# A change to a kernel

A Trainium2 kernel in raw Bass. Each change is traced through the code before it is run; then its result is given, and at the end why.

## The kernel

This version passes the check below. Parts that the changes do not touch are left out, as marked.

~~~python
from contextlib import ExitStack
import concourse.bass as bass
from concourse import mybir
F32 = mybir.dt.float32
F32R = mybir.dt.float32r
ACT = mybir.ActivationFunctionType
ALU = mybir.AluOpType
AX_X = mybir.AxisListType.X
P = 128
T = 512
HI, LO = 0, 1
XK_KHI, XK_KLO, XK_ROWS = 8, 9, 10
# ... lines 13 to 16 left out
        self.B, _, self.D = x.shape
# ... lines 18 to 22 left out
        self.ST = T // P
# ... lines 24 to 26 left out
def split_matmul(pe, out, lhs_hi, lhs_lo, rhs_hi, rhs_lo, start, stop):
    pe.matmul(out, lhs_hi, rhs_hi, start=start, stop=False)
    pe.matmul(out, lhs_hi, rhs_lo, start=False, stop=False)
    return pe.matmul(out, lhs_lo, rhs_hi, start=False, stop=stop)
def split_matmuls(pe, out, lhs, rhs):
    n = len(lhs)
    for k in range(n):
        last = split_matmul(pe, out, *lhs[k], *rhs[k], k == 0, k == n - 1)
    return last
def free_semaphores(nc, sems):
    nc.clear_and_free_semaphores(sems)
    nc.all_engine_barrier()
def layer_norm(dve, chain, n0, src, dst, stats, mv, sc, var_ok, std_ok, std_count, done):
    tiles = src.shape[1]
    for s in range(tiles):
        dve.bn_stats(stats[:, s], src[:, s]).then_inc(chain, 1)
    for s in range(tiles):
        dve.wait_ge(chain, n0 + s + 1)
        dve.bn_aggr(mv[:, s], stats[:, s]).then_inc(chain, 1)
    n = n0 + 2 * tiles
    dve.wait_ge(chain, n)
    dve.tensor_scalar(sc[:, 0], mv[:, :, 1], EPS, None, ALU.add).then_inc(var_ok, 1)
    dve.wait_ge(std_ok, std_count)
    dve.reciprocal(sc[:, 2], sc[:, 1]).then_inc(chain, 1)
    dve.wait_ge(chain, n + 1)
    dve.tensor_tensor(sc[:, 3], sc[:, 0], sc[:, 2], ALU.mult).then_inc(chain, 1)
    dve.wait_ge(chain, n + 2)
    dve.tensor_tensor(sc[:, 4], sc[:, 1], sc[:, 3], ALU.add).then_inc(chain, 1)
    dve.wait_ge(chain, n + 3)
    dve.tensor_scalar(sc[:, 3], sc[:, 4], 0.5, None, ALU.mult).then_inc(chain, 1)
    dve.wait_ge(chain, n + 4)
    dve.reciprocal(sc[:, 5], sc[:, 3]).then_inc(chain, 1)
    dve.wait_ge(chain, n + 5)
    for s in range(tiles):
        done(dve.tensor_scalar(dst[:, s], src[:, s], mv[:, s, 0:1], sc[:, 5, s:s + 1], ALU.subtract, ALU.mult))
    return n + 5
def prepare(nc, dm, g, x, ctx_in, Wq, Wk, Wv, Wo, in_proj, conv_w, conv_b, xproj, dtproj, dt_b, a_log, d_skip, scr):
    B, KT, ST, CT, N, R, H, HD = dm.B, dm.KT, dm.ST, dm.CT, dm.N, dm.R, dm.H, dm.HD
    with ExitStack() as ctx:
        sb = lambda n, s, d=F32: ctx.enter_context(nc.sbuf_tensor(n, s, d))
        ps = lambda n: ctx.enter_context(nc.psum_tensor(n, [P, T], F32))
# ... lines 68 to 83 left out
        wo_in = sb("wo_in", [P, H // B, dm.D])
        wo_sp = sb("wo_sp", [P, H // B, 2, dm.D], F32R)
        x_nat = sb("x_nat", [P, ST, T])
        xn = sb("xn", [P, ST, T])
        stats = sb("stats", [P, ST, 6])
        mv = sb("mv", [P, ST, 2])
# ... lines 90 to 96 stand in the diff
        acc = sb("acc", [P, KT, T])
        u = sb("u", [P, KT, T])
        u_kept = sb("u_kept", [P, KT, T])
        wraw, wi_nat = u_kept[:, :, 0:HD * 2], u_kept[:, :, T - dm.C:]
# ... lines 101 to 105 left out
        mam = sb("mam", [P, 3, KT, T])
        tpx = [ps("tpx0"), ps("tpx1")]
        cps, kps, vps, mps = ps("cps"), ps("kps"), ps("vps"), ps("mps")
        xps = [ps("xps0"), ps("xps1")]
# ... lines 110 to 120 stand in the diff
        wo_v = scr.wo.rearrange("(b h) p two f -> b p h two f", b=B)
        wq_v = scr.wq.rearrange("h p two k c -> k two p h c")
        @block.sync
        def _(sp):
            sp.sem_inc(xk_st, 16)
            sp.sem_inc(v_st, 16)
            sp.sem_inc(mam_st, 64)
            sp.sem_inc(bc_st, 32)
            sp.sem_inc(wq_st, 32)
            sp.dma_start(x_nat[:], x[0].rearrange("(s p) f -> p s f", p=P)).then_inc(x_in, 16)
# ... lines 131 to 141 left out
            sp.sem_inc(wo_st, 16)
            sp.sem_inc(kt_st, 16)
            def weights(f):
                sp.wait_ge(wq_st, f * 32 + 32)
                sp.dma_start(wq_in[:], Wq.rearrange("(k p) n -> k p n", p=P)[f]).then_inc(wq_ld, 16)
                sp.wait_ge(wo_st, f * 16 + 16)
                sp.dma_start(wo_in[:], Wo.rearrange("(b h p) f -> b p h f", p=P, b=B)[f]).then_inc(wo_ld, 16)
            def body(g_, f):
                if f == 0:
                    weights(0)
                if f is not None and f + 1 < B:
# ... lines 153 to 155 left out
                    sp.dma_start(x_nat[:], x[f + 1].rearrange("(s p) f -> p s f", p=P)).then_inc(x_in, 16)
                if g_ is not None:
                    sp.wait_ge(xd_ok, g_ + 1)
                    for two in range(2):
                        sp.dma_start(bc_v[g_, two], xdbl[R + two * N:R + (two + 1) * N, :]).then_inc(bc_st, 16)
                if f is not None:
# ... lines 162 to 165 left out
                    sp.dma_start(wq_v[f, LO], wq_lo[:].bitcast(F32).rearrange("p (h c) -> p h c", c=HD))\
                        .then_inc(wq_st, 16)
                    sp.wait_ge(wo_l, f + 1)
                    sp.dma_start(wo_v[f], wo_sp[:].bitcast(F32)).then_inc(wo_st, 16)
                    sp.wait_ge(xk_lo, f * 4 + 4 + 2)
# ... lines 171 to 178 stand in the diff
                    for e in range(KT):
                        sp.wait_ge(dtu_ok, g_ * 4 + e + 1 + 4)
                        sp.wait_ge(y0_ok, g_ * 4 + e + 1 + 4)
                        sp.dma_start(scr.mam[g_, :, :, e], mam[:, :, e]).then_inc(mam_st, 16)
# ... lines 183 to 185 left out
            sp.wait_ge(wo_st, 16 * B + 16)
            sp.wait_ge(mam_st, 64 * B + 64)
            sp.wait_ge(xk_st, 16 * B + 16)
            sp.wait_ge(kt_st, 16 * B + 16)
            sp.wait_ge(v_st, 16 * B + 16)
            sp.wait_ge(bc_st, 32 * B + 32)
        def correct(eng, g_, e):
            eng.wait_ge(lmin, g_ * 4 + e + 1)
            eng.tensor_tensor(ew[:, e], ea[:, e], ew[:, e], ALU.subtract).then_inc(cor_ok, 1)
        def sum_dt(eng, g_, e):
            eng.wait_ge(r_ok, g_ * 4 + e + 1 + 4)
            eng.wait_ge(cor_ok, g_ * 4 + e + 1 + 4)
            eng.wait_ge(mam_st, g_ * 64 + 64)
            eng.tensor_tensor(mam[:, DT, e], vraw[:, e], ew[:, e], ALU.add).then_inc(dt_ok, 1)
# ... lines 200 to 205 left out
        def _(pool):
            pool.sem_inc(cor_ok, 4)
            pool.sem_inc(dt_ok, 4)
            pool.sem_inc(dtu_ok, 4)
# ... lines 210 to 214 left out
            def body(g_, f):
                if f is not None:
                    pool.wait_ge(wq_h, f + 1)
                    pool.tensor_tensor(wq_lo[:], wq_in[:], wq_hi[:].bitcast(F32), ALU.subtract).then_inc(wq_l, 1)
                    pool.wait_ge(wo_h, f + 1)
                    pool.tensor_tensor(wo_sp[:, :, LO], wo_in[:], wo_sp[:, :, HI].bitcast(F32), ALU.subtract)\
                        .then_inc(wo_l, 1)
# ... lines 222 to 230 left out
            def times_u(g_, e):
                pool.wait_ge(dt_ok, g_ * 4 + e + 1 + 4)
                pool.wait_ge(kept, g_ * 4 + e + 1 + 4)
                pool.tensor_tensor(mam[:, DTU, e], mam[:, DT, e], u_kept[:, e], ALU.mult).then_inc(dtu_ok, 1)
            batches(pool, body)
        @block.scalar
        def _(act):
# ... lines 238 to 240 left out
            act.sem_inc(v_sb, 1)
            act.sem_inc(y0_ok, 4)
            act.wait_ge(w_tp, 1)
            act.copy(wi_t[:, 0], tpx[0][:]).then_inc(w_sb, 1)
            act.wait_ge(w_tp, 2)
            act.copy(wi_t[:, 1], tpx[1][:]).then_inc(w_sb, 1)
            act.wait_ge(w_tp, 3)
            act.copy(xp_t[:], cps[:, 0:KT * (R + 2 * N)]).then_inc(w_sb, 1)
            act.wait_ge(w_tp, 4)
            act.copy(dp_t[:], kps[0:R, :]).then_inc(w_sb, 1)
            act.wait_ge(w_in, 160)
            act.activation(alog[:], alog[:], ACT.Exp).then_inc(a_ok, 1)
            def body(g_, f):
                if f is not None:
                    for k in range(CT):
                        act.wait_ge(c_ps, f * 2 + k + 1)
                        act.copy(c_t[:, k], cps[:]).then_inc(ct_ok, 1)
                    act.wait_ge(var_ok, f + 1)
                    act.activation(sc[:, 1], sc[:, 0], ACT.Sqrt).then_inc(std_ok, 1)
                    for e in range(KT):
                        act.wait_ge(x_ps, f * 4 + e + 1)
                        act.wait_ge(conv, f * 16 + 13 + e)
                        act.copy(x_pad[:, e, 3:3 + T], xps[e % 2][:]).then_inc(xpad_ok, 1)
                if g_ is not None:
                    act.wait_ge(m_ps, g_ * 5 + 1 + 5)
                    act.wait_ge(bc_st, g_ * 32 + 32)
                    act.copy(xdbl[:], mps[0:R + 2 * N, :]).then_inc(xd_ok, 1)
                if f is not None:
                    act.wait_ge(wo_ld, f * 16 + 16)
                    act.wait_ge(wo_st, f * 16 + 16)
                    act.copy(wo_sp[:, :, HI], wo_in[:]).then_inc(wo_h, 1)
                    for k in range(KT):
                        if k == 0:
                            act.wait_ge(xk_st, f * 16 + 16)
                        act.wait_ge(tpx_ps, f * 4 + k + 1 + 4)
                        act.copy(xk[:, k], tpx[k % 2][:]).then_inc(xk_hi, 1)
                    for e in range(KT):
                        if e == 0:
                            act.wait_ge(m_ps, f * 5 + 1)
                        act.wait_ge(kept, f * 4 + e + 1)
                        act.wait_ge(conv, f * 16 + 12 + e + 1 + 16)
                        act.activation(u[:, e], acc[:, e], ACT.Silu).then_inc(u_ok, 1)
                if g_ is not None:
                    for e in range(KT):
                        act.wait_ge(av, g_ * 4 + e + 1)
                        act.activation(ea[:, e], ea[:, e], ACT.Exp).then_inc(e_ok, 1)
                    for e in range(KT):
                        act.wait_ge(e_ok, g_ * 4 + e + 1)
                        act.wait_ge(r_ok, g_ * 4 + e + 1)
                        act.activation(el[:, e], ea[:, e], ACT.Ln, bias=1.0).then_inc(l_ok, 1)
                if f is not None:
                    act.wait_ge(k_ps, f + 1)
                    act.wait_ge(kt_st, f * 16 + 16)
                    act.copy(xk[:, XK_KHI], kps[:]).then_inc(k_hi, 1)
                    act.wait_ge(v_ps, f * 2 + 1)
# ... lines 296 to 302 stand in the diff
                        act.wait_ge(kept, g_ * 4 + e + 1 + 4)
                        act.activation(mam[:, Y0, e], u_kept[:, e], ACT.Copy, scale=dsk[:, e:e + 1]).then_inc(y0_ok, 1)
            batches(act, body)
        @block.vector
        def _(dve):
            dve.sem_inc(xk_lo, 2)
            dve.sem_inc(k_lo, 1)
            dve.sem_inc(conv, 16)
# ... lines 311 to 316 stand in the diff
            dve.wait_ge(w_spl, 2)
            dve.tensor_tensor(wk_sp[:, LO], wraw[:, :, 0:HD], wk_sp[:, HI].bitcast(F32), ALU.subtract).then_inc(w_spl, 1)
            dve.tensor_tensor(wv_sp[:, LO], wraw[:, :, HD:2 * HD], wv_sp[:, HI].bitcast(F32),
                              ALU.subtract).then_inc(w_spl, 1)
            dve.wait_ge(a_ok, 1)
            dve.tensor_scalar(g.a_neg[:].rearrange("p n k -> p k n"), alog[:], -1.0, None, ALU.mult).then_inc(a_ok, 1)
            dve.wait_ge(zpad, 1)
            def convolve(f, j):
                for e in range(KT):
                    if j == 0:
                        dve.wait_ge(xpad_ok, f * 4 + e + 1 + 2)
                        dve.wait_ge(u_ok, f * 4 + e + 1)
                        ins = dve.tensor_scalar(acc[:, e], x_pad[:, e, 3:3 + T], cw[:, e, 3:4], cb[:, e:e + 1],
                                                ALU.mult, ALU.add)
                    else:
                        dve.wait_ge(conv, f * 16 + (j - 1) * 4 + e + 1 + 16)
                        ins = dve.scalar_tensor_tensor(acc[:, e], x_pad[:, e, 3 - j:3 - j + T],
                                                       cw[:, e, 3 - j:4 - j], acc[:, e], ALU.mult, ALU.add)
                    ins.then_inc(conv, 1)
            def x_low(f, k):
                dve.wait_ge(xk_hi, f * 4 + k + 1)
                dve.tensor_tensor(xk[:, 4 + k], tpx[k % 2][:], xk[:, k].bitcast(F32), ALU.subtract).then_inc(xk_lo, 1)
            def dt_raw(g_, e):
                dve.wait_ge(m_ps, g_ * 5 + e + 2 + 5)
                dve.wait_ge(dt_ok, g_ * 4 + e + 1)
                dve.tensor_scalar(vraw[:, e], dps[e % 2][:], db[:, e:e + 1], None, ALU.add).then_inc(dv, 1)
            def body(g_, f):
                if f is not None:
                    dve.wait_ge(x_in, f * 16 + 16)
                    dve.wait_ge(tpx_ps, f * 4 + 4)
                    n = layer_norm(dve, chain, 0, x_nat, xn, stats, mv, sc, var_ok, std_ok, f + 1,
                                   lambda ins: ins.then_inc(xn_ok, 1))
                    dve.wait_ge(chain, n)
                    dve.wait_ge(xn_ok, f * 4 + 4)
                    dve.sem_clear(chain)
# ... lines 352 to 357 left out
                if g_ is not None:
                    for e in range(KT):
                        dve.wait_ge(u_ok, g_ * 4 + e + 1 + 4)
                        dve.wait_ge(dtu_ok, g_ * 4 + e + 1)
                        dve.wait_ge(y0_ok, g_ * 4 + e + 1)
                        dve.tensor_copy(u_kept[:, e], u[:, e]).then_inc(kept, 1)
# ... lines 364 to 371 left out
                if g_ is not None:
                    for e in range(KT):
                        dve.wait_ge(dv, g_ * 4 + e + 1 + 1)
                        dve.wait_ge(cor_ok, g_ * 4 + e + 1)
                        dve.scalar_tensor_tensor(ea[:, e], vraw[:, e], -1.0, vraw[:, e], ALU.mult, ALU.min)\
                            .then_inc(av, 1)
                    for e in range(KT):
                        dve.wait_ge(e_ok, g_ * 4 + e + 1)
                        dve.tensor_scalar(ew[:, e], ea[:, e], 1.0, -1.0, ALU.add, ALU.add).then_inc(w_ok, 1)
                    for e in range(KT):
                        dve.wait_ge(l_ok, g_ * 4 + e + 1)
                        dve.wait_ge(w_ok, g_ * 4 + e + 1)
                        dve.tensor_tensor(el[:, e], el[:, e], ew[:, e], ALU.min).then_inc(lmin, 1)
                    for e in range(KT):
                        dve.wait_ge(lmin, g_ * 4 + e + 1)
                        dve.scalar_tensor_tensor(vraw[:, e], vraw[:, e], 0.0, el[:, e], ALU.max, ALU.add).then_inc(r_ok, 1)
                        if f is None:
                            sum_dt(dve, g_, e)
# ... lines 390 to 395 stand in the diff
            pe.sem_inc(tpx_ps, 4)
            pe.sem_inc(m_ps, 5)
            pe.wait_ge(ident1, 1)
# ... lines 399 to 419 left out
            def dt_project(g_, e):
                if e >= 2:
                    pe.wait_ge(dv, g_ * 4 + e)
                pe.matmul(dps[e % 2][:], dp_t[:, e * P:e * P + P], xdbl[0:R, :], start=True, stop=True).then_inc(m_ps, 1)
            def context(g_, f):
                for k in range(CT):
                    if k == 0:
                        if g_ is not None:
                            pe.wait_ge(dv, g_ * 4 + 1)
# ... lines 429 to 439 left out
            def body(g_, f):
                if f is not None:
                    context(g_, f)
                if g_ is not None:
                    pe.wait_ge(u_ok, g_ * 4 + 4 + 4)
                    pe.wait_ge(dv, g_ * 4 + 1)
# ... lines 446 to 448 left out
                    pe.wait_ge(xd_ok, g_ + 1)
# ... lines 450 to 454 left out
                if f is None:
                    return
                pe.wait_ge(xk_lo, f * 4 + 4 + 2)
# ... lines 458 to 464 stand in the diff
                    last = pe.transpose(vps[:, s * P:s * P + P], v_t[:, s * P:s * P + P], ident[:])
                last.then_inc(v_ps, 1)
            batches(pe, body)
def attention_and_scan(nc, dm, g, x, scr):
    B, KT, ST, N, H, HD = dm.B, dm.KT, dm.ST, dm.N, dm.H, dm.HD
    GH = 4
    STEPS = GH * ST
# ... lines 472 to 477 left out
    T_LAG, V_LAG = 5, 6
# ... lines 479 to 483 left out
    FIRST_SCAN = [sum(SCANS[:i]) for i in range(STEPS + 1)]
    with ExitStack() as ctx:
        sb = lambda n, s, d=F32: ctx.enter_context(nc.sbuf_tensor(n, s, d))
        ps = lambda n: ctx.enter_context(nc.psum_tensor(n, [P, T], F32))
        ident = g.ident
# ... lines 489 to 498 stand in the diff
        d_a = sb("d_a", [P, DA, T])
        hb = sb("hb", [P, HB, T])
        bcs = sb("bcs", [P, 2, 2, T])
        nmax = sb("nmax", [P, STEPS])
        rsum = sb("rsum", [P, STEPS])
        rinv = sb("rinv", [P, STEPS])
        qps, ops = ps("qps"), ps("ops")
# ... lines 506 to 514 stand in the diff
        wq_in, bc_in, v_in = several("wq_in", GH), several("bc_in", 2), several("v_in", ST)
        dt_in, y_in, y_st = several("dt_in", KT), several("y_in", KT), several("y_st", KT)
        block = ctx.enter_context(nc.Block())
        @block.sync
        def _(sp):
            def load_xk(b):
                sp.dma_start(xk_s[:, b % 2].bitcast(F32), scr.xk[b]).then_inc(xk_in, 16)
            def load_wq(G):
                sp.dma_start(wq_s[:, G % GH].bitcast(F32), scr.wq[G % H]).then_inc(wq_in[G % GH], 16)
            def load_wo(it):
                h0 = it % TPB * GH
                sp.dma_start(wo_s[:].bitcast(F32), scr.wo[h0:h0 + GH].rearrange("h p two f -> p h two f"))\
                    .then_inc(wo_in, 16)
# ... lines 528 to 530 left out
            def load_dt(b, k):
                sp.dma_start(mam_s[:, DT:DTU + 1, k], scr.mam[b, :, DT:DTU + 1, k]).then_inc(dt_in[k], 16)
            def load_y(b, k):
                sp.dma_start(mam_s[:, Y0, k], scr.mam[b, :, Y0, k]).then_inc(y_in[k], 16)
# ... lines 535 to 541 stand in the diff
            for k in range(KT):
                load_dt(0, k)
            load_wq(1)
            load_bc(1)
# ... lines 546 to 551 left out
            sp.wait_ge(q_ps, 1)
            load_wq(GH)
            load_wo(0)
            sp.dma_start(xa[:], x[0].rearrange("(s p) f -> p s f", p=P)).then_inc(x_in, 16)
            for it in range(TURNS):
                b = it // TPB
                new = it % TPB == 0
                for j in range(GH):
# ... lines 560 to 570 left out
                    if new and j == 1 and b:
                        for t in range(ST):
                            sp.wait_ge(pv, it * STEPS - ST + t + 1 + 2)
# ... lines 574 to 577 left out
                    if G + 1 + GH < B * H:
                        sp.wait_ge(q_ps, G + 2)
                        load_wq(G + 1 + GH)
                    if new and j == 1:
                        if b + 1 < B:
                            if b:
                                sp.wait_ge(s_ps, it * STEPS + 8)
                                sp.wait_ge(xk_in, 16 * (b + 1))
                            load_xk(b + 1)
                    if j == 2 and it:
                        sp.wait_ge(out_ps, it * ST + 4)
                        load_wo(it)
                    if j == 3 and new and b:
                        sp.wait_ge(acc, it * ST + 2)
                        sp.dma_start(scr.x1[b - 1], xa[:]).then_inc(x1_st, 16)
                        sp.wait_ge(x1_st, 16 * b)
                        sp.dma_start(xa[:], x[b].rearrange("(s p) f -> p s f", p=P)).then_inc(x_in, 16)
# ... lines 595 to 597 left out
            sp.wait_ge(acc, TURNS * ST + 2)
# ... lines 599 to 602 left out
        class Turn:
            def __init__(self, it, g4, g16, first=False, final=False, tail=False):
                self.it, self.g4, self.g16, self.first, self.final, self.tail = it, g4, g16, first, final, tail
            def has(self, i):
                return not (self.first and i < 0) and not (self.tail and i >= 0) and not (self.final and i >= STEPS)
        def turns(eng, body):
            body(Turn(0, 0, 0, first=True))
            with eng.Fori(1, TURNS - 1) as it:
                body(Turn(it, eng.snap(it * GH), eng.snap(it * STEPS)))
            body(Turn(TURNS - 1, (TURNS - 1) * GH, (TURNS - 1) * STEPS, final=True))
            body(Turn(TURNS, TURNS * GH, TURNS * STEPS, tail=True))
        @block.tensor
        def _(pe):
            pe.sem_inc(s_ps, 8)
            pe.sem_inc(t_ps, 8)
            pe.sem_inc(pv, 2)
            pe.sem_inc(out_ps, 4)
            def project(u, slot, j, k):
                if k == 0:
                    pe.wait_ge(wq_in[j % GH], (u.it + j // GH) * 16 + 16)
                    pe.wait_ge(q_lo, u.g4 + (j + 1))
                last = split_matmul(pe, qps[:], wq_s[:, j % GH, HI, k], wq_s[:, j % GH, LO, k], xk_s[:, slot, k],
                                    xk_s[:, slot, 4 + k], k == 0, k == KT - 1)
                if k == KT - 1:
                    last.then_inc(q_ps, 1)
            def scores(u, slot, i):
                j, s = divmod(i, ST)
                if s == 0:
                    pe.wait_ge(q_lo, u.g4 + (j + 2))
                pe.wait_ge(p_exp, u.g16 + (i + 1))
                c = slice(s * P, s * P + P)
                split_matmul(pe, sps[s % 2][:], q_s[:, j % 2, HI, c], q_s[:, j % 2, LO, c], xk_s[:, slot, XK_KHI],
                             xk_s[:, slot, XK_KLO], True, True).then_inc(s_ps, 1)
            def transpose(u, i):
# ... lines 637 to 643 stand in the diff
            def values(u, i):
                j, t = i // ST, i % ST
                if j % GH == 0:
# ... lines 647 to 655 stand in the diff
                    pe.wait_ge(wo_in, u.it * 16)
                pe.wait_ge(acc, u.g4 + (s - ST + 1))
                c = slice(s * P, s * P + P)
                split_matmuls(pe, ups[s % 2][:], [(o_s[:, h, HI, c], o_s[:, h, LO, c]) for h in range(GH)],
                              [(wo_s[:, h, HI], wo_s[:, h, LO]) for h in range(GH)]).then_inc(out_ps, 1)
            def body(u):
                if u.first:
                    pe.wait_ge(xk_in, 16)
                    for k in range(KT):
                        project(u, 0, 0, k)
                if not u.tail:
# ... lines 667 to 670 left out
                for i in range(STEPS):
                    if u.has(i):
                        scores(u, slot, i)
                    if u.has(i - T_LAG):
                        transpose(u, i - T_LAG)
                    for j, k in PROJECT.get(i, ()):
                        if u.has(j * ST) and not u.tail:
                            if j == GH and k == 0:
                                pe.wait_ge(xk_in, (u.it + 1) // TPB * 16 + 16)
                            project(u, after if j == GH else slot, j, k)
                    if u.has(i - V_LAG):
                        values(u, i - V_LAG)
                    if not u.first and OUT0 <= i < OUT0 + ST:
                        output(u, i - OUT0)
            turns(pe, body)
# ... lines 686 to 692 stand in the diff
                act.activation(q_s[:, j % 2, HI], qps[:], ACT.Copy, scale=SCALE).then_inc(q_hi, 1)
            def exps(u, i):
                j, s = divmod(i, ST)
                if s == 0:
                    act.wait_ge(t_ps, u.g16 + (i + 4))
# ... lines 698 to 707 stand in the diff
                act.copy(o_s[:, j % GH, HI], ops[:]).then_inc(o_hi, 1)
            def decay(u, k):
                if k < KT:
                    act.wait_ge(dt_in[k], u.it // TPB * 16 + 16)
                act.wait_ge(m_scan, u.g16 + (k + 1))
                n = u.it % TPB * NG + k // KT
                act.activation(d_a[:, k % DA], mam_s[:, DT, k % KT], ACT.Exp,
                               scale=g.a_neg[:, n, k % KT:k % KT + 1]).then_inc(m_da, 1)
# ... lines 716 to 721 stand in the diff
                    if i % ST == V_LAG % ST and u.has(i - V_LAG - ST):
                        o_high(u, (i - V_LAG - ST) // ST)
# ... lines 724 to 737 stand in the diff
                dve.wait_ge(q_hi, u.g4 + (j + 1))
                dve.scalar_tensor_tensor(q_s[:, j % 2, LO], qps[:], SCALE, q_s[:, j % 2, HI].bitcast(F32),
                                         ALU.mult, ALU.subtract).then_inc(q_lo, 1)
# ... lines 741 to 753 stand in the diff
                    .then_inc(o_lo, 1)
            def add_out(u, s):
                if s == 0:
                    dve.wait_ge(x_in, (u.it - 1) // TPB * 16 + 16)
                dve.wait_ge(out_ps, u.g4 + (s + 1))
                dve.wait_ge(acc, u.g4 + (s - ST + 2))
                dve.tensor_tensor(xa[:, s], ups[s % 2][:], xa[:, s], ALU.add).then_inc(acc, 1)
            def scan(u, k):
                dve.wait_ge(m_da, u.g16 + (k + 1))
                dve.wait_ge(m_dbu, u.g16 + (k + 1))
                dve.tensor_tensor_scan(hb[:, k % HB], d_a[:, k % DA], hb[:, k % HB], 0.0, ALU.mult, ALU.add)\
                    .then_inc(m_scan, 1)
            def times_c(u, k):
                dve.wait_ge(m_scan, u.g16 + (k + 1 + DA))
                dve.tensor_tensor(hb[:, k % HB], hb[:, k % HB], bcs[:, k // KT % 2, 1], ALU.mult).then_inc(m_prod, 1)
            def body(u):
# ... lines 770 to 776 stand in the diff
                        q_low(u, Q_OUT[i])
                    if not u.tail:
# ... lines 779 to 787 stand in the diff
                                times_c(u, k - 1)
                    if not u.first and OUT0 <= i < OUT0 + ST:
                        add_out(u, i - OUT0)
            turns(dve, body)
        @block.gpsimd
        def _(pool):
            pool.sem_inc(m_add, HB)
            def dbu(u, k):
# ... lines 796 to 800 left out
                pool.wait_ge(m_add, u.g16 + (k + 1))
                pool.tensor_tensor(hb[:, k % HB], mam_s[:, DTU, k % KT], bcs[:, n % 2, 0], ALU.mult).then_inc(m_dbu, 1)
            def add_y(u, k):
                if 0 <= k < KT:
                    pool.wait_ge(y_in[k], u.it // TPB * 16 + 16)
                pool.wait_ge(m_prod, u.g16 + (k + 1))
                pool.wait_ge(m_add, u.g16 + (k - KT + 1 + HB))
                y = mam_s[:, Y0, k % KT]
                pool.tensor_tensor(y, y, hb[:, k % HB], ALU.add).then_inc(m_add, 1)
            def body(u):
                for k in range(PIECES):
                    if u.has(k):
                        dbu(u, k)
                    if u.has(k - ADD_LAG):
                        add_y(u, k - ADD_LAG)
            turns(pool, body)
def transposed_weights(nc, dm, g, gate_w, fc1_w, fc2_w, up_w, down_w):
    KT, E, L, S = dm.KT, dm.E, dm.L, dm.S
    LT, SJ = L // P, S // P
    with ExitStack() as ctx:
        sb = lambda n, s, d=F32: ctx.enter_context(nc.sbuf_tensor(n, s, d))
# ... lines 822 to 828 left out
        gt_in, f1_in, f2_in, up_in, dn_in, w_ps, w_hi, w_lo = [
            ctx.enter_context(nc.semaphore("w_" + n)) for n in "gt_in f1_in f2_in up_in dn_in w_ps w_hi w_lo".split()]
        block = ctx.enter_context(nc.Block())
        items = [(gt_in, [gt_n[:, k * P:k * P + P] for k in range(KT)], g.gate_t[:, HI], g.gate_t[:, LO])]
        for i in range(LT):
            items.append((f1_in, [f1_n[:, i, k * P:k * P + P] for k in range(KT)],
                          g.fc1_t[:, HI, :, i * P:i * P + P], g.fc1_t[:, LO, :, i * P:i * P + P]))
            items.append((f2_in, [f2_n[:, k, i * P:i * P + P] for k in range(KT)], g.fc2_t[:, HI, i], g.fc2_t[:, LO, i]))
        for j in range(SJ):
            items.append((up_in, [up_n[:, j, k * P:k * P + P] for k in range(KT)],
                          g.up_t[:, HI, :, j * P:j * P + P], g.up_t[:, LO, :, j * P:j * P + P]))
        for j in range(SJ):
            items.append((dn_in, [dn_n[:, k, j * P:j * P + P] for k in range(KT)], g.dn_t[:, HI, j], g.dn_t[:, LO, j]))
# ... lines 842 to 872 left out
def gate_route_shared(nc, dm, g, gate_bias, scr):
    B, KT, ST, E, L, S = dm.B, dm.KT, dm.ST, dm.E, dm.L, dm.S
# ... lines 875 to 879 left out
    with ExitStack() as ctx:
        sb = lambda n, s, d=F32: ctx.enter_context(nc.sbuf_tensor(n, s, d))
        ps = lambda n: ctx.enter_context(nc.psum_tensor(n, [P, T], F32))
# ... lines 883 to 1209 left out
def routed_experts(nc, dm, g, w1, w2, scr):
    E, I, L, B = dm.E, dm.I, dm.L, dm.B
# ... lines 1212 to 1216 left out
    with ExitStack() as ctx:
        sb = lambda n, s, d=F32: ctx.enter_context(nc.sbuf_tensor(n, s, d))
        ps = lambda n: ctx.enter_context(nc.psum_tensor(n, [P, T], F32))
# ... lines 1220 to 1224 left out
        rc = sb("rc", [P, 2, T])
# ... lines 1226 to 1231 left out
        (wt_ps, w_hi, w_lo, z_ps, r_ok, c_ok, h_ok, hh_ok, hl_ok, y_ps, ye_hi, ye_lo) = [
            ctx.enter_context(nc.semaphore("e_" + n)) for n in names]
# ... lines 1234 to 1343 left out
        def _(dve):
# ... lines 1345 to 1351 left out
            def low(n4, n):
                dve.wait_ge(hh_ok, n4 + (n + 1))
                dve.tensor_tensor(h_s[:, n, LO], hf[:, n], h_s[:, n, HI].bitcast(F32), ALU.subtract).then_inc(hl_ok, 1)
# ... lines 1355 to 1358 left out
            def expert(X, q, half, n2, n4, pair, first):
                for m in range(2):
                    dve.wait_ge(w_hi, n2 + (m + 1))
                    dve.tensor_tensor(w_s[:, q, m, LO], wps[m][:], w_s[:, q, m, HI].bitcast(F32), ALU.subtract)\
# ... lines 1363 to 1369 left out
            def finish(half, X):
                last_tiles(TILES * X - TILES)
                for l in range(LT):
                    for c in range(TC):
                        dve.wait_ge(ye_hi, half * LT * TC + l * TC + c + 1)
                        tok = slice(half * HTOK + c * T, half * HTOK + c * T + T)
                        dve.tensor_tensor(g.yl[:, LO, l, tok], yps[l][c][:], g.yl[:, HI, l, tok].bitcast(F32),
                                          ALU.subtract).then_inc(ye_lo, 1)
            halves(dve, expert, finish)
def routed_output(nc, dm, g, scr, out):
    B, ST, LT = dm.B, dm.ST, dm.L // P
    with ExitStack() as ctx:
        part = ctx.enter_context(nc.sbuf_tensor("part", [P, B, ST, T], F32))
        ops = [ctx.enter_context(nc.psum_tensor(f"o{i}", [P, T], F32)) for i in range(4)]
        o_ps, o_ok, o_st = [ctx.enter_context(nc.semaphore("o_" + n)) for n in "ps ok st".split()]
# ... lines 1385 to 1395 left out
        def _(pe):
            for n in range(B * ST):
                if n >= 4:
                    pe.wait_ge(o_ok, n - 3)
                c = slice(n * P, n * P + P)
                split_matmuls(pe, ops[n % 4][:], [(g.yl[:, HI, l, c], g.yl[:, LO, l, c]) for l in range(LT)],
                              [(g.fc2_t[:, HI, l], g.fc2_t[:, LO, l]) for l in range(LT)]).then_inc(o_ps, 1)
        @block.vector
        def _(dve):
            for n in range(B * ST):
# ... lines 1406 to 1409 left out
                dve.tensor_tensor(part[:, b, s], part[:, b, s], ops[n % 4][:], ALU.add).then_inc(o_ok, 1)
# ... lines 1411 to 1414 left out
def program(nc, a, out):
    dm = Dims(a["x"], a["ctx_1024"], a["L0_attn_Wq"], a["L0_attn_Wk"], a["L0_xattn_in_proj_w"], a["L0_xattn_x_proj_w"],
              a["L0_xattn_dt_proj_w"], a["L0_xattn_A_log"], a["L0_ffn_w1"])
    dm.S = a["L0_ffn_shared_up_w"].shape[0]
    scr = Scratch()
    dram = lambda n, s, d=F32: nc.dram_tensor("s_" + n, s, d, kind="Internal").ap()
# ... lines 1421 to 1427 stand in the diff
    scr.part = dram("part", [dm.B, P, dm.ST, dm.D])
    scr.cw = dram("cw", [dm.E, dm.B * T])
    scr.y = dram("y", [dm.B, P, dm.KT, T])
    with ExitStack() as ctx:
        g = Held()
        g.ident = ctx.enter_context(nc.sbuf_tensor("ident", [P, P], F32))
        g.a_neg = ctx.enter_context(nc.sbuf_tensor("a_neg", [P, dm.N, dm.KT], F32))
# ... lines 1435 to 1471 left out
~~~

## The check

Each version is built for the chip and then run in the instruction-level simulator with its race detector on. The run must end, and the outputs must be finite and agree with the reference within bounds. A version can fail by a data race, a semaphore race, a deadlock, NaN or inf, wrong values, a read of memory that it has not written, or a refusal by the build. The simulator fills memory that was never written with NaN and refuses most reads of bytes that still belong to an earlier tile.

## Change 1, to the kernel above

~~~diff
--- before.py
+++ after.py
@@ -90,7 +90,7 @@
         sc = sb("sc", [P, 6, ST])
         xk = sb("xk", [P, XK_ROWS, T], F32R)
         v_t = sb("v_t", [P, T])
-        v_nat = sb("v_nat", [P, T])
+        v_nat = sb("v_nat", [P, 2, T], F32R)
         c_nat = sb("c_nat", [P, ST, dm.C])
         c_t = sb("c_t", [P, CT, T])
         x_pad = sb("x_pad", [P, KT, T + 4])
@@ -110,11 +110,11 @@
         dps = [mps, cps]
         names = ("w_in wq_ld wq_h wq_l wq_st ident0 ident1 w_tp w_sb w_spl zpad a_ok x_in c_in xn_ok var_ok "
                  "std_ok tpx_ps xk_hi xk_lo k_ps k_hi k_lo v_ps v_sb c_ps ct_ok x_ps xpad_ok conv u_ok m_ps "
-                 "xd_ok dv av e_ok l_ok w_ok r_ok cor_ok dt_ok dtu_ok y0_ok chain xk_st v_st mam_st bc_st lmin wo_ld wo_h wo_l wo_st kt_st kept").split()
+                 "xd_ok dv av e_ok l_ok w_ok r_ok cor_ok dt_ok dtu_ok y0_ok chain xk_st v_st mam_st bc_st lmin wo_ld wo_h wo_l wo_st kt_st kept v_lo").split()
         (w_in, wq_ld, wq_h, wq_l, wq_st, ident0, ident1, w_tp, w_sb, w_spl, zpad, a_ok, x_in, c_in, xn_ok, var_ok,
          std_ok, tpx_ps, xk_hi, xk_lo, k_ps, k_hi, k_lo, v_ps, v_sb, c_ps, ct_ok, x_ps, xpad_ok, conv, u_ok, m_ps,
          xd_ok, dv, av, e_ok, l_ok, w_ok, r_ok, cor_ok, dt_ok, dtu_ok, y0_ok, chain, xk_st, v_st, mam_st,
-         bc_st, lmin, wo_ld, wo_h, wo_l, wo_st, kt_st, kept) = sems = [nc.alloc_semaphore("p_" + n) for n in names]
+         bc_st, lmin, wo_ld, wo_h, wo_l, wo_st, kt_st, kept, v_lo) = sems = [nc.alloc_semaphore("p_" + n) for n in names]
         ctx.callback(free_semaphores, nc, sems)
         block = ctx.enter_context(nc.Block())
         bc_v = scr.bc.rearrange("b n two t -> b two n t")
@@ -171,8 +171,8 @@
                     sp.dma_start(scr.xk[f, :, 0:XK_KHI], xk[:, 0:XK_KHI].bitcast(F32)).then_inc(xk_st, 16)
                     if f + 1 < B:
                         weights(f + 1)
-                    sp.wait_ge(v_sb, f * 2 + 3)
-                    sp.dma_start(scr.v[f], v_nat[:]).then_inc(v_st, 16)
+                    sp.wait_ge(v_lo, f + 2)
+                    sp.dma_start(scr.v[f], v_nat[:].bitcast(F32)).then_inc(v_st, 16)
                     sp.wait_ge(k_lo, f + 2)
                     sp.dma_start(scr.xk[f, :, XK_KHI:XK_ROWS], xk[:, XK_KHI:XK_ROWS].bitcast(F32)).then_inc(kt_st, 16)
                 if g_ is not None:
@@ -296,7 +296,7 @@
                     act.copy(v_t[:], vps[:]).then_inc(v_sb, 1)
                     act.wait_ge(v_ps, f * 2 + 2)
                     act.wait_ge(v_st, f * 16 + 16)
-                    act.copy(v_nat[:], vps[:]).then_inc(v_sb, 1)
+                    act.copy(v_nat[:, HI], vps[:]).then_inc(v_sb, 1)
                 if g_ is not None:
                     act.wait_ge(mam_st, g_ * 64 + 64)
                     for e in range(KT):
@@ -311,6 +311,7 @@
             dve.sem_inc(dv, 1)
             dve.sem_inc(r_ok, 4)
             dve.sem_inc(kept, 4)
+            dve.sem_inc(v_lo, 1)
             dve.wait_ge(w_in, 160)
             dve.tensor_copy(wk_sp[:, HI], wraw[:, :, 0:HD]).then_inc(w_spl, 1)
             dve.tensor_copy(wv_sp[:, HI], wraw[:, :, HD:2 * HD]).then_inc(w_spl, 1)
@@ -390,6 +391,8 @@
                 if f is not None:
                     dve.wait_ge(k_hi, f + 1)
                     dve.tensor_tensor(xk[:, XK_KLO], kps[:], xk[:, XK_KHI].bitcast(F32), ALU.subtract).then_inc(k_lo, 1)
+                    dve.wait_ge(v_sb, f * 2 + 3)
+                    dve.tensor_tensor(v_nat[:, LO], vps[:], v_nat[:, HI].bitcast(F32), ALU.subtract).then_inc(v_lo, 1)
             batches(dve, body)
         @block.tensor
         def _(pe):
@@ -458,7 +461,7 @@
                 rhs = [(xk[:, k], xk[:, 4 + k]) for k in range(KT)]
                 pe.wait_ge(k_lo, f + 1)
                 split_matmuls(pe, kps[:], [(wk_sp[:, HI, k], wk_sp[:, LO, k]) for k in range(KT)], rhs).then_inc(k_ps, 1)
-                pe.wait_ge(v_sb, f * 2 + 1)
+                pe.wait_ge(v_lo, f + 1)
                 split_matmuls(pe, vps[:], [(wv_sp[:, HI, k], wv_sp[:, LO, k]) for k in range(KT)], rhs).then_inc(v_ps, 1)
                 pe.wait_ge(v_sb, f * 2 + 2)
                 for s in range(ST):
@@ -489,10 +492,10 @@
         xk_s = sb("xk_s", [P, 2, XK_ROWS, T], F32R)
         wq_s = sb("wq_s", [P, GH, 2, KT, HD], F32R)
         wo_s = sb("wo_s", [P, GH, 2, dm.D], F32R)
-        v_s = sb("v_s", [P, T])
+        v_s = sb("v_s", [P, 2, T], F32R)
         q_s = sb("q_s", [P, 2, 2, T], F32R)
         p_s = sb("p_s", [P, 2, ST, T])
-        pt_s = sb("pt_s", [P, 2, T])
+        pt_s = sb("pt_s", [P, 2, 2, T], F32R)
         o_s = sb("o_s", [P, GH, 2, T], F32R)
         xa = sb("xa", [P, ST, T])
         mam_s = sb("mam_s", [P, 3, KT, T])
@@ -506,9 +509,9 @@
         sps = [ps("sps0"), ps("sps1")]
         tps = [ps("tps0"), ps("tps1")]
         ups = [ps("ups0"), ps("ups1")]
-        names = ("xk_in wo_in x_in q_ps q_hi q_lo s_ps smax p_exp rc p_nrm t_ps pt_sb pv o_hi o_lo out_ps acc "
+        names = ("xk_in wo_in x_in q_ps q_hi q_lo s_ps smax p_exp rc p_nrm t_ps pt_hi pt_lo pv o_hi o_lo out_ps acc "
                  "m_da m_dbu m_scan m_prod m_add x1_st").split()
-        (xk_in, wo_in, x_in, q_ps, q_hi, q_lo, s_ps, smax, p_exp, rc, p_nrm, t_ps, pt_sb, pv, o_hi, o_lo,
+        (xk_in, wo_in, x_in, q_ps, q_hi, q_lo, s_ps, smax, p_exp, rc, p_nrm, t_ps, pt_hi, pt_lo, pv, o_hi, o_lo,
          out_ps, acc, m_da, m_dbu, m_scan, m_prod, m_add, x1_st) = [
             ctx.enter_context(nc.semaphore("a_" + n)) for n in names]
         several = lambda n, m: [ctx.enter_context(nc.semaphore(f"a_{n}{j}")) for j in range(m)]
@@ -535,7 +538,7 @@
             def store_y(b, k):
                 sp.dma_start(scr.y[b, :, k], mam_s[:, Y0, k]).then_inc(y_st[k], 16)
             def load_v(b, t):
-                sp.dma_start(v_s[:, t * P:t * P + P], scr.v[b, :, t * P:t * P + P]).then_inc(v_in[t], 16)
+                sp.dma_start(v_s[:, :, t * P:t * P + P].bitcast(F32), scr.v[b, :, :, t * P:t * P + P]).then_inc(v_in[t], 16)
             load_wq(0)
             load_xk(0)
             load_bc(0)
@@ -637,7 +640,7 @@
                 j, t = i // ST, i % ST
                 if t == 0:
                     pe.wait_ge(p_nrm, u.g16 + (i + ST))
-                pe.wait_ge(pt_sb, u.g16 + (i + 1))
+                pe.wait_ge(pt_lo, u.g16 + (i + 1))
                 for s in range(ST):
                     last = pe.transpose(tps[t % 2][:, s * P:s * P + P], p_s[:, j % 2, s, t * P:t * P + P], ident[:])
                 last.then_inc(t_ps, 1)
@@ -647,9 +650,10 @@
                     pe.wait_ge(v_in[t], (u.it + j // GH) // TPB * 16 + 16)
                 if t == 0:
                     pe.wait_ge(o_lo, u.g4 + (j + 1))
-                pe.wait_ge(pt_sb, u.g16 + (i + 3))
-                pe.matmul(ops[:], v_s[:, t * P:t * P + P], pt_s[:, t % 2], start=t == 0, stop=t == ST - 1)\
-                    .then_inc(pv, 1)
+                pe.wait_ge(pt_lo, u.g16 + (i + 3))
+                c = slice(t * P, t * P + P)
+                split_matmul(pe, ops[:], v_s[:, HI, c], v_s[:, LO, c], pt_s[:, t % 2, HI], pt_s[:, t % 2, LO],
+                             t == 0, t == ST - 1).then_inc(pv, 1)
             def output(u, s):
                 if s == 0:
                     pe.wait_ge(o_lo, u.g4 + 1)
@@ -686,7 +690,6 @@
         @block.scalar
         def _(act):
             act.sem_inc(p_exp, 2)
-            act.sem_inc(pt_sb, 2)
             def q_high(u, j):
                 act.wait_ge(q_ps, u.g4 + (j + 1))
                 act.wait_ge(s_ps, u.g16 + (j * ST + 4))
@@ -698,10 +701,14 @@
                 act.wait_ge(smax, u.g16 + (i + 1))
                 act.activation(p_s[:, j % 2, s], sps[s % 2][:], ACT.Exp, bias=nmax[:, i:i + 1],
                                accum_out=rsum[:, i:i + 1]).then_inc(p_exp, 1)
-            def pt_out(u, i):
+            def normalise(u, i):
+                act.wait_ge(rc, u.g16 + (i + 1))
+                p = p_s[:, i // ST % 2, i % ST]
+                act.activation(p, p, ACT.Copy, scale=rinv[:, i % STEPS:i % STEPS + 1]).then_inc(p_nrm, 1)
+            def pt_high(u, i):
                 act.wait_ge(t_ps, u.g16 + (i + 1 + 8))
                 act.wait_ge(pv, u.g16 + (i + 1))
-                act.copy(pt_s[:, i % 2], tps[i % 2][:]).then_inc(pt_sb, 1)
+                act.copy(pt_s[:, i % 2, HI], tps[i % 2][:]).then_inc(pt_hi, 1)
             def o_high(u, j):
                 act.wait_ge(out_ps, u.g4 + j // GH * ST + 4)
                 act.wait_ge(pv, u.g16 + (j * ST + ST + 2))
@@ -716,6 +723,8 @@
             def body(u):
                 if u.first:
                     q_high(u, 0)
+                if u.tail:
+                    normalise(u, -1)
                 for i in range(STEPS):
                     if i in Q_OUT and not u.tail and u.has(Q_OUT[i] * ST):
                         q_high(u, Q_OUT[i])
@@ -724,14 +733,17 @@
                     if not u.tail:
                         for k in range(FIRST_SCAN[i], FIRST_SCAN[i + 1]):
                             decay(u, k)
+                        if u.has(i - 1):
+                            normalise(u, i - 1)
                         exps(u, i)
                     if u.has(i - T_LAG):
-                        pt_out(u, i - T_LAG)
+                        pt_high(u, i - T_LAG)
             turns(act, body)
         @block.vector
         def _(dve):
             dve.sem_inc(q_lo, 1)
             dve.sem_inc(o_lo, 1)
+            dve.sem_inc(pt_lo, 2)
             dve.sem_inc(acc, 2)
             dve.sem_inc(m_scan, DA)
             def q_low(u, j):
@@ -741,13 +753,13 @@
             def row_max(u, i):
                 dve.wait_ge(s_ps, u.g16 + (i + 1 + 8))
                 dve.tensor_reduce(nmax[:, i:i + 1], sps[i % 2][:], axis=AX_X, op=ALU.max, negate=True).then_inc(smax, 1)
-            def normalise(u, i):
-                s = i % ST
+            def row_scale(u, i):
                 dve.wait_ge(p_exp, u.g16 + (i + 1 + 2))
                 dve.reciprocal(rinv[:, i % STEPS:i % STEPS + 1], rsum[:, i % STEPS:i % STEPS + 1]).then_inc(rc, 1)
-                dve.wait_ge(rc, u.g16 + (i + 1))
-                dve.tensor_scalar(p_s[:, i // ST % 2, s], p_s[:, i // ST % 2, s], rinv[:, i % STEPS:i % STEPS + 1], None,
-                                  ALU.mult).then_inc(p_nrm, 1)
+            def pt_low(u, i):
+                dve.wait_ge(pt_hi, u.g16 + (i + 1))
+                dve.tensor_tensor(pt_s[:, i % 2, LO], tps[i % 2][:], pt_s[:, i % 2, HI].bitcast(F32), ALU.subtract)\
+                    .then_inc(pt_lo, 1)
             def o_low(u, j):
                 dve.wait_ge(o_hi, u.g4 + (j + 1))
                 dve.tensor_tensor(o_s[:, j % GH, LO], ops[:], o_s[:, j % GH, HI].bitcast(F32), ALU.subtract)\
@@ -770,7 +782,7 @@
                 if u.first:
                     q_low(u, 0)
                 if u.tail:
-                    normalise(u, -1)
+                    row_scale(u, -1)
                     times_c(u, -1)
                 for i in range(STEPS):
                     if i in Q_OUT and not u.tail and u.has(Q_OUT[i] * ST):
@@ -779,9 +791,11 @@
                         row_max(u, i)
                     if i % ST == V_LAG % ST and u.has(i - V_LAG - ST):
                         o_low(u, (i - V_LAG - ST) // ST)
+                    if u.has(i - T_LAG):
+                        pt_low(u, i - T_LAG)
                     if not u.tail:
                         if u.has(i - 1):
-                            normalise(u, i - 1)
+                            row_scale(u, i - 1)
                         for k in range(FIRST_SCAN[i], FIRST_SCAN[i + 1]):
                             scan(u, k)
                             if u.has(k - 1):
@@ -1421,7 +1435,7 @@
     scr.wq = dram("wq", [dm.H, P, 2, dm.KT, dm.HD])
     scr.wo = dram("wo", [dm.H, P, 2, dm.D])
     scr.xk = dram("xk", [dm.B, P, XK_ROWS, T])
-    scr.v = dram("v", [dm.B, P, T])
+    scr.v = dram("v", [dm.B, P, 2, T])
     scr.mam = dram("mam", [dm.B, P, 3, dm.KT, T])
     scr.bc = dram("bc", [dm.B, dm.N, 2, T])
     scr.x1 = dram("x1", [dm.B, P, dm.ST, dm.D])
~~~

### Trace

1. The diff, hunk by hunk.
- `v_nat` becomes [P, 2, T] F32R.
- New semaphore `p_v_lo`.
- SP: the store of `v_nat` waits on `v_lo >= f+2` instead of `v_sb`, and moves both halves through a bitcast.
- ACT: the second copy out of `vps` writes `v_nat[:, HI]`.
- DVE: `v_lo` is pre-incremented by 1.
- DVE: new subtract into `v_nat[:, LO]` from `vps`, after `v_sb >= 2f+3`.
- PE: the V projection into `vps` waits on `v_lo >= f+1` instead of `v_sb >= 2f+1`.
- `v_s` becomes [P, 2, T] and `pt_s` [P, 2, 2, T], both F32R.
- `pt_sb` is replaced by `pt_hi` and `pt_lo`.
- `load_v` loads both halves.
- `transpose` waits on `pt_lo`.
- `values` waits on `pt_lo` and issues a `split_matmul` into `ops`.
- ACT loses the pre-increment of `pt_sb`.
- ACT gains `normalise`; `pt_out` becomes `pt_high`.
- ACT body calls `normalise(u, -1)` in the tail and `normalise(u, i-1)` before `exps`.
- DVE pre-increments `pt_lo` by 2.
- DVE `normalise` becomes `row_scale` (reciprocal only); `pt_low` is new.
- DVE body calls `row_scale` and `pt_low`.
- `scr.v` becomes [B, P, 2, T].

2. The `v_lo` chain in `prepare`. `v_sb` starts at 1 and ACT adds 2 per batch: the `v_t` copy gives 2f+2, the `v_nat[:, HI]` copy gives 2f+3. DVE waits for 2f+3 (3, 5, 7), so HI is complete before the subtract. `v_lo` starts at 1 and is f+2 after batch f. SP waits for f+2: the subtract of batch f, which follows the HI copy. Can batch f overwrite `v_nat` while store f-1 reads it? ACT waits `v_st >= f*16+16` (16 pre-incremented plus f stores) before HI, and DVE follows HI through `v_sb`. Both writes are behind the store.

3. The `vps` bank. PE at f=0 needs `v_lo >= 1`, met by the pre-increment; at f=1 it needs 2, the subtract of batch 0, which is the last reader of `vps` and implies `v_sb >= 3`, the old condition. The transposes into `vps` still wait `v_sb >= 2f+2`. Within a batch ACT and DVE do not read the bank together, since DVE waits for ACT's completion count. Is there a cycle? DVE's subtract needs ACT's copy, which needs `v_ps >= 2f+2` and store f-1; PE there needs `k_lo >= f+1`, `v_lo >= f+1` and `xk_lo` of batch f, all issued earlier on DVE. No cycle appears in the printed lines.

4. `tps` and `pt_s`. With n = g16+i: `pt_hi` starts at 0 and is n+1 after `pt_high(n)`; `pt_low(n)` waits for n+1 and leaves `pt_lo` at n+3. `values(n)` waits n+3, its own LO half. `transpose(n)` waits n+1: n=0 and 1 pass on the pre-increment of 2, n=2 needs 3, which is `pt_low(0)`, the last reader of `tps[0]`. `pt_high(n)` waits `pv >= n+1`; `pv` starts at 2 and is n+3 after `values(n)`, so this is `values(n-2)`, the last reader of slot n%2. The LO write follows through `pt_hi`. `pv` rides on the third matmul; the Trainium skill, "TensorE: Matmul & The Clock Gate", states that matmuls complete in program order. In the tail, `has` admits i-5 = -5..-1, slots 1,0,1,0,1, continuing n=11..15 of the last turn.

5. The product. `split_matmul` sets `start` only on the first matmul at t=0 and `stop` on the last at t=3: one group of 12 in `ops`. Operands are [128,128] by [128,512], both F32R, and the HI halves of `pt_s` and of `v_nat`, from which `v_s` is loaded through `scr.v`, are written by ACT copies into F32R tiles. `load_v` moves [P, 2, 128] F32 on both sides through the bitcast, so no cast falls on the SP queue.

6. Deadlock in the attention turns. ACT step i: `normalise(i-1)` needs `row_scale(i-1)`, at DVE step i. Ahead of that DVE runs `row_max(i)` and `pt_low(i-5)`. But `pt_low(i-5)` needs `pt_high(i-5)`, which ACT issues at the end of its step i, after `normalise(i-1)`. The question is whether both fall in the same step.

7. The first turn by hand. At i=1..4, `has(i-5)` is false on both engines: DVE runs `row_max(i)`, `row_scale(i-1)`; ACT runs `normalise(i-1)`, `exps(i)`. After step 4: `rc` = 4, `p_nrm` = 4, `pt_hi` = 0.
- DVE, i=5: `row_max(5)`, then `pt_low(u, 0)` with `dve.wait_ge(pt_hi, u.g16 + (i + 1))`, that is `pt_hi >= 1`. `row_scale(u, 4)`, which raises `rc` to 5, stands after it in the body.
- ACT, i=5: `normalise(u, 4)` with `act.wait_ge(rc, u.g16 + (i + 1))`, that is `rc >= 5`. Then `exps(5)`, then `pt_high(u, 0)`, the first increment of `pt_hi`.

`rc` is incremented only in `row_scale` and `pt_hi` only in `pt_high`; the printed preambles pre-increment neither. The Trainium skill, "PSUM — Partial Sum Buffer", states that the ScalarE and VectorE queues are strict FIFO. ACT holds at `rc >= 5` with `rc` = 4, DVE holds at `pt_hi >= 1` with `pt_hi` = 0. Each increment lies behind the other engine's wait, on every schedule.

8. Is anything met before step 5 of turn 0?
- `normalise(n)` rewrites `p_s` after `rc >= n+1`; `row_scale(n)` waited `p_exp >= n+3`, the completion of `exps(n)`, so the same-engine read is ordered.
- `rinv[:, n]` is read after its own `rc` count.
- `transpose(0)` waits `p_nrm >= 4`, met by `normalise(3)` at step 4.
- The wait counts pass the same values as the old DVE `normalise`, one increment per row tile.
None of these fails.

9. Space. `prepare` grows by 2 KiB per partition (`v_nat`); the attention phase by 2 KiB (`v_s`) and 4 KiB (`pt_s`). Attention tiles printed: `xk_s` 40, `wq_s` 16 at HD=128, `wo_s` 16, `v_s` 4, `q_s` 8, `p_s` 16, `pt_s` 8, `o_s` 16, `xa` 8, `mam_s` 24, `bcs` 8 KiB, 164 KiB in all. `DA` and `HB` are in lines left out, so the total cannot be formed. PSUM use is unchanged.

10. Weighing. The `prepare` changes close in steps 2 and 3, the `tps` and `pt_s` counts in step 4. The cycle of step 7 between `normalise(4)` on ACT and `pt_low(0)` on DVE is certain and comes early in the first attention turn. A build refusal for SBUF space would come sooner but is only possible. The forecast is a deadlock.

Verdict before the run: it deadlocks (chance of passing: 2 in 100).

### Result

The version deadlocked.

~~~text
DeadlockException: Deadlock detected!
simulate(): machine quiescent with 30 timeline(s) still parked — deadlock:
  core 0 I-1327: parked on SemWait { wait: SyncWait { sync_type: semaphore, id: 122, ant_name: Some("a_m_prod"), wait_mode: sem_ge_imm, wait_value: Some(4), wait_reg: None }, receive_overhead_ns: 0 }
  core 0 I-1819: parked on SemWait { wait: SyncWait { sync_type: semaphore, id: 113, ant_name: Some("a_pt_lo"), wait_mode: sem_ge_imm, wait_value: Some(3), wait_reg: None }, receive_overhead_ns: 29 }
  core 0 I-2973: parked on SemWait { wait: SyncWait { sync_type: semaphore, id: 109, ant_name: Some("a_rc"), wait_mode: sem_ge_imm, wait_value: Some(5), wait_reg: None }, receive_overhead_ns: 8 }
[cut]
~~~

## Trying a fix

Step 7 found this. `a_rc` parked at 5 is ACT's `normalise(4)`; `a_pt_lo` at 3 is PE's `transpose(2)`, starved by `pt_low(0)`. `a_m_prod` at 4 is Pool's starved `add_y(3)`. The list is cut. Issuing `pt_high` before `decay` and `normalise` breaks the cycle.

~~~diff
--- before.py
+++ after.py
@@ -731,4 +731,6 @@
                     if i % ST == V_LAG % ST and u.has(i - V_LAG - ST):
                         o_high(u, (i - V_LAG - ST) // ST)
+                    if u.has(i - T_LAG):
+                        pt_high(u, i - T_LAG)
                     if not u.tail:
                         for k in range(FIRST_SCAN[i], FIRST_SCAN[i + 1]):
@@ -737,6 +739,4 @@
                             normalise(u, i - 1)
                         exps(u, i)
-                    if u.has(i - T_LAG):
-                        pt_high(u, i - T_LAG)
             turns(act, body)
         @block.vector
~~~

At step i, `pt_high(i-5)` needs `transpose(i-5)` and `values(i-7)`. PE reaches them after `scores(i)`, which needs `exps(i-2)`; `normalise(i-2)` and `pt_low(i-7)` are also from earlier steps. DVE then passes `pt_low(i-5)` and feeds `normalise(i-1)`. Every count stays unchanged. Decays now follow PE's transpose, but DVE's scans already followed `scores(i)`. Left-out SP waits or a hidden race remain the risk; a pass is likely. Chance of passing: 86 in 100.

The patched version passed the check.

The run confirms that issuing `pt_high` earlier cures the cycle; the patched version was not run on a chip. The cause names "PE's `transpose(2)`", but `values(0)` stands first, at step 6, and waits for 3. The forecast puts `values(i-7)` after `scores(i)`; PE issues it at step i-1. The message names no engine for the wait on `a_m_prod` at 4. It need not be `add_y(3)` on Pool: its instruction number lies below those of PE's and ACT's waits, and SP's block stands before theirs while Pool's stands after, which points rather to a wait of SP in left-out lines.

## Why change 1 failed

The rule comes from the code: the waits form a cycle across two in-order queues, so at least one of the two increments has to be issued ahead of its own engine's wait on the other. The patch does this on ACT alone; on DVE `pt_low(i-5)` still stands before `row_scale(i-1)`. In the original kernel the wait on `rc` sat on DVE directly after its increment, and DVE had no wait on `pt_out`. A chip would hang too (not run), since neither wait can ever be met.

The trace in hindsight. Step 7 decided it, and the message confirms its wait on `rc`; the cut list does not show the wait on `pt_hi`. The result settles that the build accepted the SBUF growth, which step 9 left open because `DA` and `HB` are not printed. The sum of 164 KiB recounts correctly, given its assumed HD=128, but it leaves out the small printed tiles `nmax`, `rsum` and `rinv`, 64 bytes per partition each. Step 3's "all issued earlier on DVE" rested on left-out calls of `x_low`. Step 7 assumed that the work governed by the unprinted `Q_OUT` and `SCANS` does not block earlier, and the message shows ACT did reach step 5. The patched version keeps the lines that steps 2 to 5 and 8 weigh, and they hold in the simulator.

To carry over. When a change moves work between two engines so that each waits on the other within one loop step, write out both instruction orders for the first step where the lagged stage starts. Check that on at least one of the two engines the increment is issued before that engine's own wait on the other, so that the waits do not close a cycle.
